# A change to a kernel

A Trainium2 kernel in Tile for eight cores. Each change is traced through the code before it is run; then its result is given, and at the end why.

## The inputs

From the reference program:

~~~python
kernel_name = 'mk_adj_resnorm_d2_adj_1024_f61994'
def setup_float32(seed: int = 0):
    np.random.seed(seed)
    _w = jnp.asarray
    def _rec_inputs():
        import jax
        import jax.numpy as jnp
        _gk = jax.random.key(0)
        x = -0.0002928 + 1 * jax.random.normal(jax.random.fold_in(_gk, 1), (2708, 1024), jnp.float32)
        _w = (1.0 + jnp.arange(2708, dtype=jnp.float32)) ** -0.5
        _w = _w / _w.mean()
        _pij = jnp.clip(0.0014771 * _w[:, None] * _w[None, :], 0.0, 1.0)
        _a = jax.random.uniform(jax.random.fold_in(_gk, 2), (2708, 2708)) < _pij
        _af = _a.astype(jnp.float32)
        adj = _af
        return x, adj
    x, adj = _rec_inputs()
    def _L0_gnn_setup():
        import jax, jax.numpy as jnp
        import numpy as np
        import math
        SENT_DIM = 1024
        N_SENT = 4096
        key = jax.random.key(0)
        ks = jax.random.split(key, 8)
        D = SENT_DIM
        s = 1.0 / math.sqrt(D)
        return {'sent_embed': jax.random.normal(ks[0], (N_SENT, D), dtype=jnp.float32), 'adj_tensor': jax.random.randint(ks[1], (N_SENT, N_SENT), 0, 2).astype(jnp.float32), 'W_q': jax.random.uniform(ks[2], (D, D), jnp.float32, -s, s), 'b_q': jax.random.uniform(ks[3], (D,), jnp.float32, -s, s), 'W_k': jax.random.uniform(ks[4], (D, D), jnp.float32, -s, s), 'b_k': jax.random.uniform(ks[5], (D,), jnp.float32, -s, s), 'W_v': jax.random.uniform(ks[6], (D, D), jnp.float32, -s, s), 'b_v': jax.random.uniform(ks[7], (D,), jnp.float32, -s, s)}
    _L0_gnn_all = _L0_gnn_setup()
    _L0_gnn_in = {k: v for k, v in _L0_gnn_all.items() if k in ('W_q', 'b_q', 'W_k', 'b_k', 'W_v', 'b_v', )}
    del _L0_gnn_all
    def _L1_gnn_setup():
        import jax, jax.numpy as jnp
        import numpy as np
        N = 8192
        IN_FEATURES = 1024
        OUT_FEATURES = 1024
        key = jax.random.key(0)
        k_x, k_adj, k_w, k_b = jax.random.split(key, 4)
        x = jax.random.normal(k_x, (N, IN_FEATURES), dtype=jnp.float32)
        adj = jax.random.uniform(k_adj, (N, N), dtype=jnp.float32)
        stdv = 1.0 / np.sqrt(OUT_FEATURES)
        weight = jax.random.uniform(k_w, (IN_FEATURES, OUT_FEATURES), dtype=jnp.float32, minval=-stdv, maxval=stdv)
        bias = jax.random.uniform(k_b, (OUT_FEATURES,), dtype=jnp.float32, minval=-stdv, maxval=stdv)
        return {'x': x, 'adj': adj, 'weight': weight, 'bias': bias}
    _L1_gnn_all = _L1_gnn_setup()
    _L1_gnn_in = {k: v for k, v in _L1_gnn_all.items() if k in ('weight', 'bias', )}
    del _L1_gnn_all
    return {
        "x": x,
        "adj": adj,
        "L0_gnn_W_q": _L0_gnn_in["W_q"],
        "L0_gnn_b_q": _L0_gnn_in["b_q"],
        "L0_gnn_W_k": _L0_gnn_in["W_k"],
        "L0_gnn_b_k": _L0_gnn_in["b_k"],
        "L0_gnn_W_v": _L0_gnn_in["W_v"],
        "L0_gnn_b_v": _L0_gnn_in["b_v"],
        "L1_gnn_weight": _L1_gnn_in["weight"],
        "L1_gnn_bias": _L1_gnn_in["bias"],
    }
def setup_inputs():
    return {k: jnp.asarray(v).astype(jnp.bfloat16) for k, v in setup_float32(0).items()}
~~~

## The kernel

This version passes the check below.

~~~python
import math
import concourse.bass as bass
from concourse import mybir
from concourse.libnrt import CoreAddress, get_dma_mask_from_physical, logical_to_physical_core_id
from concourse.masks import make_identity
FP = mybir.dt.float32
BF = mybir.dt.bfloat16
ALU = mybir.AluOpType
ACTF = mybir.ActivationFunctionType
N, D = 2708, 1024
GROUPS = [list(range(8))]
NI = 339
ROWS = [128, 128, 83]
FS = [8, 8, 5]
JT0 = [0, 8, 16]
NEG = 10000.0
def input_shard_spec():
    return {"L0_gnn_W_q": (None, ("core_a", "core_b")), "L0_gnn_W_k": (None, "hbm")}
def start_of(r):
    return 677 * (r // 2) + 338 * (r % 2)
def kernel(tc, ins, outs):
    with tc.manual_schedule():
        body(tc, ins, outs)
def body(tc, ins, outs):
    nc = tc.nc
    x, adj = ins["x"], ins["adj"]
    wq, bq = ins["L0_gnn_W_q"], ins["L0_gnn_b_q"]
    wk, bk = ins["L0_gnn_W_k"], ins["L0_gnn_b_k"]
    wv, bv = ins["L0_gnn_W_v"], ins["L0_gnn_b_v"]
    w1, b1 = ins["L1_gnn_weight"], ins["L1_gnn_bias"]
    out = outs[0]
    PE, V, A, G, SP = nc.tensor, nc.vector, nc.scalar, nc.gpsimd, nc.sync
    KB = 1024
    MW = 264
    with tc.sbuf_pool(name="arena", bufs=1) as ar, tc.psum_pool(name="ps", bufs=8) as pp:
        off = [0]
        def place(shape, dtype, name, at=None):
            size = 1
            for d in shape[1:]:
                size *= d
            size *= 4 if dtype == FP else 2
            size = (size + 31) // 32 * 32
            if at is None:
                at = off[0]
                off[0] += size
            return ar.tile(shape, dtype, name=name, offset=at)
        A0 = off[0]
        xT = place([128, 8, 2816], BF, "xT")
        x1g = place([128, 22, 1024], BF, "x1g", A0)
        B0 = off[0]
        xn = place([128, 22, 1024], BF, "xn")
        yg = place([128, 21, 1024], BF, "yg", B0)
        adjT = place([128, 22, 352], BF, "adjT")
        adjL = place([128, NI], BF, "adjL")
        C0 = off[0]
        off[0] += 33 * KB
        adjn = place([128, 3, N], BF, "adjn", C0)
        MG = [place([128, 8, MW], BF, f"MG{i}", C0 + 16256 + 4224 * i) for i in range(4)]
        s = place([128, 22, NI], FP, "s", C0)
        w_sb = place([128, 8, 1024], BF, "w_sb", C0)
        x1 = place([128, 3, 1024], BF, "x1", C0 + 16 * KB)
        BB = place([128, 1024], BF, "BB", C0 + 22 * KB)
        xb = [place([128, 1024], FP, f"xb{i}", C0 + 24 * KB + 4 * KB * i) for i in range(2)]
        D0 = off[0]
        off[0] += 16 * KB
        wk_sb = place([128, 8, 512], BF, "wk_sb", D0)
        WvT = place([128, 8, 1024], BF, "WvT", D0)
        E0 = off[0]
        off[0] += 15 * KB
        wq_sb = place([128, 8, 256], BF, "wq_sb", E0)
        mg_my = place([128, 4, MW], BF, "mg_my", E0 + 4 * KB)
        gf = place([128, 8], FP, "gf", E0 + 7 * KB)
        Rp = place([128, NI], FP, "Rp", E0 + 7 * KB + 64)
        wup = place([128, 512], BF, "wup", E0 + 9 * KB)
        eT = place([128, 22, NI], BF, "eT", E0)
        oT = place([128, 8, 83], BF, "oT", E0)
        yT = place([128, 8, 83], BF, "yT", E0 + 2 * KB)
        m32 = place([128, 32], FP, "m32", E0 + 10 * KB)
        comb = place([128, 128], BF, "comb", E0 + 14944)
        F0 = off[0]
        off[0] += 11 * KB
        xiT = place([128, 8, NI], BF, "xiT", F0)
        pT = place([128, 8, NI], BF, "pT", F0 + 5440)
        uT = place([128, 8, NI], BF, "uT", F0)
        zhl = [place([128, NI], BF, f"zhl{i}", F0 + 704 * i) for i in range(2)]
        tT = place([128, 8, NI], BF, "tT", F0 + 5440)
        X0 = off[0]
        xi = place([128, 3, 1024], BF, "xi")
        G0 = off[0]
        off[0] += 16 * KB
        adjc = place([128, 3, 768], BF, "adjc", G0)
        sb = [place([128, NI], BF, f"sb{i}", G0 + 4640 + 704 * i) for i in range(3)]
        Rb = place([128, NI], BF, "Rb", G0 + 4640 + 2112)
        Rhl = place([128, NI], BF, "Rhl", G0 + 7456)
        Rrow = place([128, NI], FP, "Rrow", G0 + 13 * KB)
        Rhi = place([128, NI], BF, "Rhi", G0 + 8 * KB)
        Rlo = place([128, NI], BF, "Rlo", G0 + 8 * KB + 704)
        mrow = [place([128, NI], FP, f"mrow{i}", G0 + 8 * KB + 1376 * i) for i in range(2)]
        fr = place([128, NI], FP, "fr", G0 + 8 * KB + 2752)
        fb = place([128, NI], BF, "fb", G0 + 8 * KB + 4128)
        rminP = place([128, NI], BF, "rminP", G0 + 8 * KB + 1408)
        mbc = place([128, 3, 128], BF, "mbc", G0 + 15 * KB)
        uP = place([128, 4, 512], FP, "uP", G0)
        h = [place([128, 1024], FP, f"h{i}", G0 + 4 * KB * i) for i in range(2)]
        yo = place([128, 3, 1024], BF, "yo", G0 + 8 * KB)
        BV = place([128, 1024], BF, "BV")
        idb = place([128, 128], BF, "idb")
        idf = place([128, 128], FP, "idf")
        onesb = place([128, 128], BF, "onesb")
        esum = [place([128, NI], FP, f"esum{i}", C0 + 30 * KB + 1376 * i) for i in range(2)]
        rmin = place([128, NI], BF, "rmin")
        esb = rmin
        bqs = place([128, 8], BF, "bqs")
        bks = place([128, 8], BF, "bks")
        bqk = place([128, 8], FP, "bqk")
        bqk1 = place([128, 1], FP, "bqk1")
        cT = place([128, 8], FP, "cT")
        dup = place([128, 1], FP, "dup")
        dup2 = place([128, 1], FP, "dup2")
        pick = place([128, 2], FP, "pick")
        mcol = place([128, 3], BF, "mcol")
        rinv = place([128, 3], FP, "rinv")
        st = place([128, 6, 5, 6], FP, "st")
        mv = place([128, 6, 2], FP, "mv")
        rstd = place([128, 6], FP, "rstd")
        nmr = place([128, 6], FP, "nmr")
        b1b = place([128, 8], BF, "b1b")
        b1c = place([128, 8], FP, "b1c")
        epsc = place([128, 1], FP, "epsc")
        tiny = place([128, 1], FP, "tiny")
        def bank(shape, dtype=FP):
            return pp.tile(shape, dtype, name="bank", tag="bank")
        m_scope = tc.collective(replica_groups=GROUPS, shared_outs=[m[:] for m in MG], sems=4)
        cc = m_scope.__enter__()
        wqr = wq.rearrange("(p t) d -> p t d", t=8)
        wkr = wk.rearrange("(p t) d -> p t d", t=8)
        for f in range(4):
            SP.dma_start(out=wq_sb[:, 2 * f : 2 * f + 2, :], in_=wqr[:, 2 * f : 2 * f + 2, :])
            A.dma_start(out=wk_sb[:, 2 * f : 2 * f + 2, :], in_=wkr[:, 2 * f : 2 * f + 2, :])
            if f == 1:
                SP.dma_start(out=bks[:], in_=bk.rearrange("(p t) -> p t", t=8))
                SP.dma_start(out=bqs[:], in_=bq.rearrange("(p t) -> p t", t=8))
        pid = nc.partition_id()
        sp_pid = SP.partition_id()
        base = 338 * pid + pid // 2
        SP.dma_start(out=xi[:, 0:2, :], in_=x[bass.ds(base, 256), :].rearrange("(k p) n -> p k n", k=2))
        SP.dma_start(out=xi[:83, 2, :], in_=x[bass.ds(base + 256, 83), :])
        V.memset(wup[:], 0.0)
        V.memset(epsc[:], 1e-5)
        A.activation(tiny[:], epsc[:], ACTF.Exp)
        b = bank([128, 512])
        for i in range(7):
            PE.matmul(b[:], lhsT=wup[:, :128], rhs=wup[:], start=True, stop=True)
        make_identity(nc, idb[:])
        make_identity(nc, idf[:])
        V.memset(onesb[:], 1.0)
        V.memset(mg_my[:, :, 256:], 0.0)
        V.memset(xn[:, 21, :], 0.0)
        V.memset(adjc[:, :2, 640:], 0.0)
        V.memset(adjc[:, 2, :], 0.0)
        idv = idf[:].rearrange("p (g c) -> p g c", g=4)
        V.tensor_reduce(out=dup[:], in_=idv[:, :, :24], axis=mybir.AxisListType.XY, op=ALU.add)
        V.tensor_reduce(out=dup2[:], in_=idv[:, :, 2:24:6], axis=mybir.AxisListType.XY, op=ALU.add)
        V.tensor_tensor(out=dup[:], in0=dup[:], in1=dup2[:], op=ALU.subtract)
        V.tensor_reduce(out=m32[:], in_=idf[:].rearrange("p (g c) -> p c g", g=4), axis=mybir.AxisListType.X, op=ALU.add)
        V.tensor_copy(comb[:].rearrange("p (g c) -> p g c", g=4), m32[:].unsqueeze(1).to_broadcast([128, 4, 32]))
        for q in range(2):
            V.tensor_reduce(out=pick[:, q : q + 1], in_=idv[:, :, q : q + 1], axis=mybir.AxisListType.XY, op=ALU.add)
        for r in range(8):
            G.dma_start(out=xn[3 * r : 3 * r + 3, 21, :], in_=x[start_of(r) + 336 : start_of(r) + 339, :])
        bm = [bank([128, 256]) for _ in range(4)]
        bg = [bank([128, 8]) for _ in range(2)]
        incs = []
        def m_mm(i, f):
            for t in (2 * f, 2 * f + 1):
                PE.matmul(
                    bm[i][:],
                    lhsT=wq_sb[:, t, 128 * (i // 2) : 128 * (i // 2) + 128],
                    rhs=wk_sb[:, t, 256 * (i % 2) : 256 * (i % 2) + 256],
                    start=t == 0,
                    stop=t == 7,
                )
        def g_mm(i, ts):
            for t in ts:
                PE.matmul(bg[i][:, 0:1], lhsT=wq_sb[:, t, 128 * i : 128 * i + 128], rhs=bks[:, t : t + 1], start=t == 0, stop=t == 7 and i == 0)
        def c_mm(ts):
            for t in ts:
                for q in range(4):
                    PE.matmul(
                        bg[1][:, 1 + q : 2 + q], lhsT=wk_sb[:, t, 128 * q : 128 * q + 128], rhs=bqs[:, t : t + 1], start=False, stop=t == 7 and q == 3
                    )
        def m_send(i):
            if i % 2 == 0:
                V.tensor_copy(mg_my[:, i, :128], bm[i][:, :128])
                A.copy(mg_my[:, i, 128:256], bm[i][:, 128:])
            else:
                A.copy(mg_my[:, i, :256], bm[i][:])
                V.tensor_copy(mg_my[:, i, 256 : 257 + 4 * (i // 2)], bg[i // 2][:, : 1 + 4 * (i // 2)])
            incs.append(cc.remote_dma_broadcast_einops(MG[i][:], mg_my[:, i, :], remote_sem=cc.sems[i], repeat="R p f -> S p R f"))
        for f in range(3):
            for i in range(4):
                m_mm(i, f)
        g_mm(0, range(6))
        m_mm(0, 3)
        m_send(0)
        m_mm(1, 3)
        g_mm(0, (6, 7))
        m_send(1)
        m_mm(2, 3)
        m_send(2)
        m_mm(3, 3)
        g_mm(1, range(8))
        c_mm(range(8))
        m_send(3)
        G.dma_start(out=adjn[:, 0, :], in_=adj[bass.ds(base, 128), :])
        G.dma_start(out=adjn[:, 1, :], in_=adj[bass.ds(base + 128, 128), :])
        G.dma_start(out=adjn[:83, 2, :], in_=adj[bass.ds(base + 256, 83), :])
        for i in range(4):
            cc.wait_inc(cc.sems[i], incs[i], acquire=[MG[i][:]])
        m_scope.__exit__(None, None, None)
        n_ev = [0]
        def evac(o, i):
            n_ev[0] += 1
            if n_ev[0] % 2:
                A.copy(o, i)
            else:
                V.tensor_copy(o, i)
        for k in range(3):
            w = ROWS[k]
            b = bank([128, 8, 128], BF)
            for dt in range(8):
                PE.transpose(b[:, dt, :w], xi[:w, k, dt * 128 : dt * 128 + 128], idb[:w, :w])
            A.copy(xiT[:, 0:3, k * 128 : k * 128 + w], b[:, 0:3, :w])
            V.tensor_copy(xiT[:, 3:8, k * 128 : k * 128 + w], b[:, 3:8, :w])
        V.tensor_tensor(out=bqk[:], in0=bqs[:], in1=bks[:], op=ALU.mult)
        V.reduce_sum(bqk1[:], bqk[:], axis=mybir.AxisListType.X)
        for r in range(8):
            a = start_of(r)
            if r == 6:
                for q in range(8):
                    c = start_of(q) + 256
                    SP.dma_start(out=xn[16 * q : 16 * q + 16, 16:21, :], in_=x[c : c + 80, :].rearrange("(a f) n -> a f n", f=5))
                SP.dma_start_transpose(out=xT[:, :, 2688:2720], in_=xn[:32, 21, :])
            SP.dma_start_transpose(out=xT[:, :, 256 * r : 256 * r + 256], in_=x[a : a + 256, :])
        SP.dma_start_transpose(out=xT[:, :, 2048:2176], in_=xn[:, 16, :])
        def regroup(k):
            w = ROWS[k]
            v = adjn[:w, k, :].rearrange("i (q m) -> i q m", q=4)
            o = adjc[:w, k, :640].rearrange("i (f q h a) -> i h q a f", f=5, q=4, h=2)
            ol = adjc[:w, k, 640:664].rearrange("i (q h c) -> i q h c", q=4, h=2)
            for hh in range(2):
                c0 = 338 * hh + 256
                V.tensor_copy(o[:, hh], v[:, :, c0 : c0 + 80].rearrange("i q (a f) -> i q a f", f=5))
                V.tensor_copy(ol[:, :, hh, :], v[:, :, c0 + 80 : c0 + 83])
            V.tensor_copy(
                adjc[:w, k, 672:768].rearrange("i (g c) -> i g c", g=3), adjc[:w, k, 640:672].unsqueeze(1).to_broadcast([w, 3, 32])
            )
        def trans_adj(k):
            w = ROWS[k]
            for g in range(2):
                jts = list(range(8 * g, 8 * g + 8))
                b = bank([128, 8, 128], BF)
                for jj, jt in enumerate(jts):
                    if jt < 16:
                        c0 = start_of(jt % 8) + 128 * (jt // 8)
                        blk = adjn[:w, k, c0 : c0 + 128]
                    else:
                        blk = adjc[:w, k, 128 * (jt - 16) : 128 * (jt - 16) + 128]
                    PE.transpose(b[:, jj, :w], blk, idb[:w, :w])
                n = len(jts)
                evac(adjT[:, jts[0] : jts[0] + n, 128 * k : 128 * k + w], b[:, :n, :w])
        bp = [bank([128, NI]) for _ in range(8)]
        DTS = [0, 1, 4, 5, 2, 3, 6, 7]
        for i in range(2):
            for z, dt in enumerate(DTS):
                mg = MG[2 * i + z // 4]
                for tt in range(4):
                    PE.matmul(
                        bp[dt][:],
                        lhsT=mg[:, 2 * tt + dt // 4, (dt % 2) * 128 : (dt % 2) * 128 + 128],
                        rhs=xiT[:, 2 * tt + i, :],
                        start=i == 0 and tt == 0,
                        stop=i == 1 and tt == 3,
                    )
            V.tensor_copy(gf[:, i::2], MG[2 * i + 1][:, 0::2, 256])
            for t in range(i, 8, 2):
                if t == 0:
                    V.tensor_scalar(out=Rp[:], in0=xiT[:, t, :], scalar1=gf[:, t : t + 1], scalar2=bqk1[:], op0=ALU.mult, op1=ALU.add)
                else:
                    o = Rb if t == 7 else Rp
                    V.scalar_tensor_tensor(out=o[:], in0=xiT[:, t, :], scalar=gf[:, t : t + 1], in1=Rp[:], op0=ALU.mult, op1=ALU.add)
            if i == 1:
                for hf in range(2):
                    V.tensor_copy(cT[:, 4 * hf : 4 * hf + 4], MG[3][:, hf, 257:261])
                for z, dt in enumerate(DTS):
                    if z in (1, 4):
                        V.tensor_scalar(out=pT[:, dt, :], in0=bp[dt][:], scalar1=cT[:, dt : dt + 1], scalar2=None, op0=ALU.add)
                    else:
                        A.activation(pT[:, dt, :], bp[dt][:], ACTF.Identity, bias=cT[:, dt : dt + 1])
                    if z >= 4:
                        if z < 6:
                            regroup(z - 4)
        b = bank([128, NI])
        PE.matmul(b[:], lhsT=onesb[:], rhs=Rb[:], start=True, stop=True)
        A.copy(Rrow[:], b[:])
        G.tensor_copy(Rhi[:], Rrow[:])
        G.tensor_tensor(out=Rlo[:], in0=Rrow[:], in1=Rhi[:], op=ALU.subtract)
        G.tensor_scalar(out=Rhl[:], in0=Rhi[:], scalar1=pick[:, 0:1], scalar2=None, op0=ALU.mult)
        G.tensor_scalar(out=Rlo[:], in0=Rlo[:], scalar1=pick[:, 1:2], scalar2=None, op0=ALU.mult)
        G.tensor_tensor(out=Rhl[:], in0=Rhl[:], in1=Rlo[:], op=ALU.add)
        regroup(2)
        for k in range(3):
            trans_adj(k)
        for k in range(3):
            w = (ROWS[k] + 15) // 16 * 16
            SP.dma_start_transpose(out=adjT[:, 16:21, 128 * k : 128 * k + w], in_=adjc[:w, k, :640])
        for f in range(1, 5):
            SP.dma_start_transpose(out=xT[:, :, 2048 + 128 * f : 2176 + 128 * f], in_=xn[:, 16 + f, :])
        for r in range(8):
            a = start_of(r)
            for k in range(2):
                SP.dma_start(out=xn[:, 8 * k + r, :], in_=x[a + 128 * k : a + 128 * k + 128, :])
        for g in range(1, 4):
            SP.dma_start(out=xn[32 * g : 32 * g + 24, 21, :], in_=xn[0:24, 21, :])
        for e in range(4):
            SP.dma_start_transpose(out=WvT[:, :, 256 * e : 256 * e + 256], in_=wv[256 * e : 256 * e + 256, :])
        SP.dma_start(out=BV[:], in_=bv[:].unsqueeze(0).to_broadcast([128, 1024]))
        b = bank([128, 340], BF)
        for k in range(3):
            w = ROWS[k]
            PE.transpose(b[:, k * 128 : k * 128 + w], adjc[:w, k, 640:], idb[:w, :w])
        V.tensor_copy(adjT[:, 21, :NI], b[:, :NI])
        V.tensor_scalar(out=adjL[:], in0=b[:, :NI], scalar1=dup[:], scalar2=None, op0=ALU.mult)
        SC = 1.0 / math.sqrt(D) / NEG
        order = [8 * k + r for r in range(8) for k in range(2)] + [16, 17, 18, 19, 20, 21]
        NP, NR = 10, 14
        def x_block(jt, dt):
            if jt < 16:
                c0 = 256 * (jt % 8) + 128 * (jt // 8)
                return xT[:, dt, c0 : c0 + 128]
            return xT[:, dt, 128 * jt : 128 * jt + 128]
        ZB = 6
        zb = [bank([128, NI]) for _ in range(ZB)]
        def z_mm(n):
            b = zb[n % ZB]
            if n in (NR, NR + 4):
                for g in range(4):
                    p = slice(32 * g, 32 * g + 32)
                    PE.matmul(zb[(n + g) % ZB][:], lhsT=onesb[p, :], rhs=Rhl[p, :], start=True, stop=False)
            if n == 21:
                for q in range(2):
                    PE.matmul(b[:], lhsT=comb[:], rhs=zhl[q][:], start=False, stop=q == 1)
                return
            for dt in range(8):
                PE.matmul(b[:], lhsT=x_block(order[n], dt), rhs=pT[:, dt, :], start=dt == 0 and n < NR, stop=dt == 7)
        def z_left():
            b = bank([128, NI])
            for q in range(2):
                for g in range(4):
                    PE.matmul(
                        b[32 * g : 32 * g + 32, :], lhsT=xT[:, 4 * q + g, 2688:2720], rhs=pT[:, 4 * q + g, :], start=q == 0, stop=q == 1
                    )
            A.copy(zhl[0][:], b[:])
            V.tensor_tensor(out=zhl[1][:], in0=b[:], in1=zhl[0][:], op=ALU.subtract)
        def z_min(n):
            o = rminP if n < NP else rmin
            if n == 0:
                V.tensor_copy(o[:], s[:, 0, :])
            else:
                prev = rminP if n <= NP else rmin
                V.tensor_tensor(out=o[:], in0=prev[:], in1=s[:, n, :] if n == 21 else sb[n % 3][:], op=ALU.min)
        def min_cols(m):
            b = bank([128, 3, 128], BF)
            for k in range(3):
                w = ROWS[k]
                PE.transpose(b[:w, k, :], m[:, k * 128 : k * 128 + w], idb[:])
            return b
        def min_bcast_in(b):
            V.tensor_reduce(out=mcol[:, 0:2], in_=b[:, 0:2, :], axis=mybir.AxisListType.X, op=ALU.min)
            V.tensor_reduce(out=mcol[:83, 2:3], in_=b[:83, 2, :], axis=mybir.AxisListType.X, op=ALU.min)
            V.tensor_copy(mbc[:, 0:2, :], mcol[:, 0:2].unsqueeze(2).to_broadcast([128, 2, 128]))
            V.tensor_copy(mbc[:83, 2, :], mcol[:83, 2:3].to_broadcast([83, 128]))
        def min_rows(o):
            b = bank([128, NI])
            for k in range(3):
                w = ROWS[k]
                PE.matmul(b[:, k * 128 : k * 128 + w], lhsT=mbc[:w, k, :], rhs=idb[:w, :w], start=True, stop=True)
            A.copy(o, b[:])
        def exps(n):
            A.activation(eT[:, n, :], s[:, n, :], ACTF.Exp, scale=-NEG)
        def esum_add(n):
            w = 32 if n == 21 else 128
            o = esum[0 if n < NP else 1]
            if n in (0, NP):
                G.tensor_copy(o[:], eT[:, n, :])
            else:
                G.tensor_tensor(out=o[:w], in0=o[:w], in1=eT[:w, n, :], op=ALU.add)
        def psub(n):
            G.tensor_tensor(out=s[:, n, :], in0=s[:, n, :], in1=mrow[0][:], op=ALU.subtract)
            if n > 0:
                exps(n - 1)
        nsub = 0
        z_mm(0)
        for n in range(22):
            if n < 21:
                z_mm(n + 1)
            if n == 10:
                z_left()
            if n == NP + 3:
                bt = min_cols(rminP)
            if n == NP + 5:
                min_rows(mrow[0][:])
            zs = zb[n % ZB][:]
            if n < NR:
                A.copy(s[:, n, :], zs)
                G.tensor_tensor(out=s[:, n, :], in0=s[:, n, :], in1=Rrow[:], op=ALU.add)
                zs = s[:, n, :]
            for q in [13, 14] if n == 15 else [n - 2 if n < 15 else n - 1]:
                if q > 0:
                    A.copy(sb[q % 3][:], s[:, q, :])
            V.scalar_tensor_tensor(out=s[:, n, :], in0=zs, scalar=SC, in1=adjT[:, order[n], :NI], op0=ALU.mult, op1=ALU.mult)
            for q in [13, 14] if n == 16 else [n - 3 if n < 16 else n - 2]:
                if q >= 0:
                    z_min(q)
            V.scalar_tensor_tensor(out=s[:, n, :], in0=s[:, n, :], scalar=0.0, in1=s[:, n, :], op0=ALU.is_equal, op1=ALU.subtract)
            if n == NP + 3:
                min_bcast_in(bt)
            if n >= NP + 5:
                for _ in range(2 if n % 2 == 1 else 1):
                    if nsub < NP:
                        psub(nsub)
                        nsub += 1
        z_min(20)
        z_min(21)
        while nsub < NP:
            psub(nsub)
            nsub += 1
        exps(NP - 1)
        for n in range(NP):
            esum_add(n)
        ub = [bank([128, 2, 256]) for _ in range(2)]
        QS = [21] + list(range(NP, 21))
        def u_mm(q, n):
            for hh in range(2):
                dt = 2 * q + hh
                PE.matmul(
                    ub[q][:, hh, :],
                    lhsT=xn[:, order[n], dt * 128 : dt * 128 + 128],
                    rhs=eT[:, n, :256],
                    start=n == 0 and hh == 0,
                    stop=n in (NP - 1, 20) and hh == 1,
                )
        def left_mm(bs, src, e, first):
            for hh in range(2):
                for q in range(4):
                    dt = 2 * q + hh
                    p = slice(32 * q, 32 * q + 32)
                    PE.matmul(bs[q][:, hh, :], lhsT=src[p, 21, dt * 128 : dt * 128 + 128], rhs=e[p], start=first and hh == 0, stop=False)
        def rescale(q):
            o = uP[:, q, :].rearrange("p (a i) -> p a i", a=2)
            V.tensor_tensor(out=o, in0=ub[q][:], in1=fr[:, :256].unsqueeze(1).to_broadcast([128, 2, 256]), op=ALU.mult)
        def sub_exp(n):
            V.tensor_tensor(out=s[:, n, :], in0=s[:, n, :], in1=mrow[1][:], op=ALU.subtract)
            exps(n)
            if n == 21:
                V.tensor_scalar(out=eT[:, n, :], in0=eT[:, n, :], scalar1=dup[:], scalar2=None, op0=ALU.mult)
        for n in range(NP):
            u_mm(0, n)
            u_mm(1, n)
            if n == 5:
                bt = min_cols(rmin)
                min_bcast_in(bt)
            if n == 8:
                min_rows(mrow[1][:])
                V.tensor_tensor(out=fr[:], in0=mrow[0][:], in1=mrow[1][:], op=ALU.subtract)
                A.activation(fr[:], fr[:], ACTF.Exp, scale=-NEG)
        for n in QS[:4]:
            sub_exp(n)
        V.tensor_copy(fb[:], fr[:])
        rescale(0)
        rescale(1)
        for n in QS[4:]:
            sub_exp(n)
        ub += [bank([128, 2, 256]) for _ in range(2)]
        for n in range(NP):
            u_mm(2, n)
            u_mm(3, n)
        rescale(2)
        rescale(3)
        ub = [bank([128, 2, 256]) for _ in range(4)]
        left_mm(ub, xn, eT[:, 21, :256], True)
        for q in range(4):
            for n in range(NP, 21):
                u_mm(q, n)
            o = uP[:, q, :].rearrange("p (a i) -> p a i", a=2)
            V.tensor_tensor(out=uT[:, 2 * q : 2 * q + 2, :256], in0=ub[q][:], in1=o, op=ALU.add)
        for c in range(0, NP, 4):
            w = min(4, NP - c)
            V.tensor_tensor(out=eT[:, c : c + w, :], in0=eT[:, c : c + w, :], in1=fb[:].unsqueeze(1).to_broadcast([128, w, NI]), op=ALU.mult)
        for n in range(NP, 22):
            esum_add(n)
        G.tensor_tensor(out=esum[0][:], in0=esum[0][:], in1=fr[:], op=ALU.mult)
        G.tensor_tensor(out=esb[:], in0=esum[0][:], in1=esum[1][:], op=ALU.add)
        A.activation(tiny[:], epsc[:], ACTF.Sqrt)
        SP.dma_start(out=w_sb[:], in_=w1.rearrange("(t p) e -> p t e", p=128))
        SP.dma_start(out=BB[:], in_=b1[:].unsqueeze(0).to_broadcast([128, 1024]))
        SP.dma_start(out=b1b[:], in_=b1.rearrange("(t p) -> p t", p=128))
        def sums():
            bsum = bank([128, 3])
            for k in range(3):
                w = ROWS[k]
                PE.matmul(bsum[:w, k : k + 1], lhsT=esb[:, 128 * k : 128 * k + w], rhs=onesb[:, 0:1], start=True, stop=True)
            V.reciprocal(rinv[:, 0:2], bsum[:, 0:2])
            V.reciprocal(rinv[:83, 2:3], bsum[:83, 2:3])
        def norm(hs, w, k, o, groups=2):
            m, r, nm = mv[:w, k, 0:1], rstd[:w, k : k + 1], nmr[:w, k : k + 1]
            V.bn_aggr(out=mv[:w, k, :], in_=st[:w, k, :groups, :])
            A.activation(r, mv[:w, k, 1:2], ACTF.Sqrt, bias=epsc[:w, :])
            V.reciprocal(r, r)
            V.tensor_scalar(out=nm, in0=m, scalar1=r, scalar2=-1.0, op0=ALU.mult, op1=ALU.mult)
            for z, (hk, c0, c1) in enumerate(hs):
                if z == 0:
                    A.activation(o[:, c0:c1], hk[:w, : c1 - c0], ACTF.Identity, scale=r, bias=nm)
                else:
                    V.tensor_scalar(out=o[:, c0:c1], in0=hk[:w, : c1 - c0], scalar1=m, scalar2=r, op0=ALU.subtract, op1=ALU.mult)
        def parts(k):
            if k < 2:
                return [(range(1, 4), 2 * k), (range(4, 8), 2 * k + 1)]
            return [(range(r, r + 1), r + 3) for r in range(1, 8)]
        def send_first(cc, k):
            w = ROWS[k]
            for arm in tc.SwitchCoreId([mybir.EngineType.Pool], n=128):
                me = arm.logical % 8
                if me == 0:
                    if k == 0:
                        cc.wait_entry_barrier(synchronizes=[])
                    for rs, sem in parts(k):
                        total = 0
                        for r in rs:
                            a = logical_to_physical_core_id(arm.logical + r, arm.node_id_4)
                            total += bin(get_dma_mask_from_physical(a, arm.pa.phys)).count("1")
                        cc.wait_inc(cc.sems[sem], total, acquire=[yg[:w, 7 * k + rs[0] - 1 : 7 * k + rs[-1], :]])
                    continue
                z = logical_to_physical_core_id(arm.logical - me, arm.node_id_4)
                to = CoreAddress.from_physical(z)
                cc.remote_dma(
                    yg[:w, 7 * k + me - 1, :],
                    yo[:w, k, :],
                    remote_sem=cc.sems[next(sem for rs, sem in parts(k) if me in rs)],
                    pid=to.pnc,
                    routing_id=to.rid,
                    dma_engine_mask=get_dma_mask_from_physical(arm.pa.phys, z),
                )
        def store(k):
            with tc.If(sp_pid == 0):
                for r in range(8):
                    src = yo[:, k, :] if r == 0 else yg[:, 7 * k + r - 1, :]
                    a = start_of(r) + 128 * k
                    if k < 2:
                        SP.dma_start(out=out[a : a + 128, :], in_=src)
                    else:
                        n = 82 + r % 2
                        SP.dma_start(out=out[a : a + n, :], in_=src[:n, :])
        def send(cc, dst, src, k):
            if k < 2:
                o = dst[:, 8 * k : 8 * k + 8, :]
                inc = cc.remote_dma_broadcast_einops(o, src[:, k, :], remote_sem=cc.sems[k], repeat="R p n -> S p R n")
                acq = [o]
            else:
                o = dst[:, 16:21, :]
                inc = cc.remote_dma_broadcast_einops(
                    o, src[:80, k, :], remote_sem=cc.sems[k], repeat="R (a f) n -> S (R a) f n", sizes={"a": 16}
                )
                acq = [o]
                for g in range(4):
                    ol = dst[32 * g : 32 * g + 24, 21, :]
                    inc += cc.remote_dma_broadcast_einops(ol, src[80:83, k, :], remote_sem=cc.sems[k], repeat="R c n -> S (R c) n")
                    acq.append(ol)
            cc.wait_inc(cc.sems[k], inc, acquire=acq)
        V.tensor_copy(b1c[:], b1b[:])
        def t_mm(q, jt):
            for hh in range(2):
                dt = 2 * q + hh
                PE.matmul(
                    tb[q][:, hh, :],
                    lhsT=x1g[:, jt, dt * 128 : dt * 128 + 128],
                    rhs=adjT[:, jt, :256],
                    start=jt == 0 and hh == 0,
                    stop=jt == 20 and hh == 1,
                )
        G.memset(x1g[:, 21, :], 0.0)
        with tc.collective(replica_groups=GROUPS, shared_outs=[x1g[:]], sems=3) as cc:
            for k in range(3):
                w, i0 = ROWS[k], 128 * k
                if k == 2:
                    bs = [bank([128, 2, 83]) for _ in range(4)]
                    left_mm(bs, xn, eT[:, 21, 256:], True)
                    for q in range(4):
                        for n in range(21):
                            for hh in range(2):
                                dt = 2 * q + hh
                                PE.matmul(
                                    bs[q][:, hh, :],
                                    lhsT=xn[:, order[n], dt * 128 : dt * 128 + 128],
                                    rhs=eT[:, n, 256:],
                                    start=False,
                                    stop=n == 20 and hh == 1,
                                )
                        V.tensor_copy(uT[:, 2 * q : 2 * q + 2, 256:], bs[q][:])
                hk = h[k % 2]
                if k < 2:
                    bo = [bank([128, 512]) for _ in range(2)]
                    for dts in (range(6), range(6, 8)):
                        for n2 in range(2):
                            for dt in dts:
                                PE.matmul(
                                    bo[n2][:], lhsT=uT[:, dt, i0 : i0 + w], rhs=WvT[:, dt, 512 * n2 : 512 * n2 + 512], start=dt == 0, stop=dt == 7
                                )
                    if k == 0:
                        sums()
                    src = [t[:] for t in bo]
                else:
                    bo = [bank([128, 4, 83]) for _ in range(2)]
                    for eh in range(2):
                        for dts in (range(6), range(6, 8)):
                            for eb in range(4 * eh, 4 * eh + 4):
                                for dt in dts:
                                    PE.matmul(
                                        bo[eh][:, eb % 4, :],
                                        lhsT=WvT[:, dt, 128 * eb : 128 * eb + 128],
                                        rhs=uT[:, dt, 256:],
                                        start=dt == 0 and eb % 4 == 0,
                                        stop=dt == 7 and eb % 4 == 3,
                                    )
                    A.copy(oT[:, 0:4, :], bo[0][:])
                    V.tensor_copy(oT[:, 4:8, :], bo[1][:])
                    tb = [bank([128, 2, 256]) for _ in range(4)]
                    for q in range(4):
                        t_mm(q, 0)
                    bt = bank([128, 1024], BF)
                    for eb in range(8):
                        PE.transpose(bt[:83, 128 * eb : 128 * eb + 128], oT[:, eb, :], idb[:])
                    src = [bt[:, 512 * n2 : 512 * n2 + 512] for n2 in range(2)]
                for n2 in range(2):
                    c0 = n2 * 512
                    hh = hk[:w, c0 : c0 + 512]
                    V.scalar_tensor_tensor(out=hh, in0=src[n2][:w], scalar=rinv[:w, k : k + 1], in1=BV[:w, c0 : c0 + 512], op0=ALU.mult, op1=ALU.add)
                    V.scalar_tensor_tensor(out=hh, in0=hh, scalar=0.0, in1=xi[:w, k, c0 : c0 + 512], op0=ALU.max, op1=ALU.add)
                    V.bn_stats(out=st[:w, k, n2, :], in_=hh)
                norm([(hk, 0, 1024)], w, k, x1[:w, k, :])
                send(cc, x1g, x1, k)
                if k < 2:
                    G.tensor_tensor(out=xb[k][:w, :], in0=x1[:w, k, :], in1=BB[:w, :], op=ALU.add)
        with tc.collective(replica_groups=GROUPS, shared_outs=[yg[:]], sems=11) as cc:
            for jt in range(1, 16):
                for q in range(4):
                    t_mm(q, jt)
            left_mm(tb, x1g, adjL[:, :256], False)
            for q in range(4):
                for jt in range(16, 21):
                    t_mm(q, jt)
                evac(tT[:, 2 * q : 2 * q + 2, :256], tb[q][:])
            for k in range(3):
                w, i0 = ROWS[k], 128 * k
                if k == 2:
                    bs = [bank([128, 2, 83]) for _ in range(4)]
                    left_mm(bs, x1g, adjL[:, 256:], True)
                    for q in range(4):
                        for jt in range(21):
                            for hh in range(2):
                                dt = 2 * q + hh
                                PE.matmul(
                                    bs[q][:, hh, :],
                                    lhsT=x1g[:, jt, dt * 128 : dt * 128 + 128],
                                    rhs=adjT[:, jt, 256:NI],
                                    start=False,
                                    stop=jt == 20 and hh == 1,
                                )
                        evac(tT[:, 2 * q : 2 * q + 2, 256:], bs[q][:])
                if k < 2:
                    hk = h[k][:]
                    for g in range(2):
                        c0, c1 = 512 * g, 512 * g + 512
                        b = bank([128, 512])
                        for dt in range(8):
                            PE.matmul(b[:], lhsT=tT[:, dt, i0 : i0 + w], rhs=w_sb[:, dt, c0:c1], start=dt == 0, stop=dt == 7)
                        V.tensor_tensor(out=hk[:, c0:c1], in0=b[:], in1=xb[k][:, c0:c1], op=ALU.add)
                        V.bn_stats(out=st[:, 3 + k, g, :], in_=hk[:, c0:c1])
                    norm([(hk, 0, 1024)], w, 3 + k, yo[:, k, :], 2)
                else:
                    yb = [bank([128, 83]) for _ in range(5)]
                    zt = [bank([128, 512], BF), bank([128, 384], BF), bank([128, 128], BF)]
                    def y_x1(eb):
                        PE.matmul(yb[eb % 5][:], lhsT=x1[:83, 2, 128 * eb : 128 * eb + 128], rhs=idb[:83, :83], start=True, stop=False)
                    def y_mm(eb):
                        for dt in range(8):
                            PE.matmul(yb[eb % 5][:], lhsT=w_sb[:, dt, 128 * eb : 128 * eb + 128], rhs=tT[:, dt, 256:], start=False, stop=dt == 7)
                        A.activation(yT[:, eb, :], yb[eb % 5][:], ACTF.Identity, bias=b1c[:, eb : eb + 1])
                    def y_trans(eb):
                        z, c = (0, eb) if eb < 4 else (1, eb - 4) if eb < 7 else (2, 0)
                        PE.transpose(zt[z][:83, 128 * c : 128 * c + 128], yT[:, eb, :], idb[:])
                        if eb in (3, 6, 7):
                            V.bn_stats(out=st[:83, 5, z, :], in_=zt[z][:83, :])
                    for eb in range(5):
                        y_x1(eb)
                    for eb in range(8):
                        if eb >= 5:
                            y_x1(eb)
                        y_mm(eb)
                        if eb >= 2:
                            y_trans(eb - 2)
                    y_trans(6)
                    y_trans(7)
                    norm([(zt[0], 0, 512), (zt[1], 512, 896), (zt[2], 896, 1024)], 83, 5, yo[:83, 2, :], 3)
                send_first(cc, k)
                store(k)
~~~

## The check

Each version is built for the chip and then run in the instruction-level simulator with its race detector on. The run must end, and the outputs must be finite and agree with the reference within bounds. A version can fail by a data race, a semaphore race, a deadlock, NaN or inf, wrong values, a read of memory that it has not written, or a refusal by the build. The simulator fills memory that was never written with NaN and refuses most reads of bytes that still belong to an earlier tile. Tile gives a tile its slot at its first write; tiles of one tag take their slots in the order in which the code first writes them, while other ready work may be reordered; a deadlock over slots is found when the kernel is built.

## Change 1, to the kernel above

~~~diff
--- before.py
+++ after.py
@@ -194,7 +194,8 @@
                 V.tensor_copy(mg_my[:, i, :128], bm[i][:, :128])
                 A.copy(mg_my[:, i, 128:256], bm[i][:, 128:])
             else:
-                A.copy(mg_my[:, i, :256], bm[i][:])
+                if i == 1:
+                    A.copy(mg_my[:, i, :256], bm[i][:])
                 V.tensor_copy(mg_my[:, i, 256 : 257 + 4 * (i // 2)], bg[i // 2][:, : 1 + 4 * (i // 2)])
             incs.append(cc.remote_dma_broadcast_einops(MG[i][:], mg_my[:, i, :], remote_sem=cc.sems[i], repeat="R p f -> S p R f"))
         for f in range(3):
@@ -209,6 +210,15 @@
         m_mm(2, 3)
         m_send(2)
         m_mm(3, 3)
+        A.copy(mg_my[:, 3, :256], bm[3][:])
+        for k in range(3):
+            w = ROWS[k]
+            for hf in range(2):
+                b = bank([128, 4, 128], BF)
+                for dt in range(4):
+                    c = 512 * hf + 128 * dt
+                    PE.transpose(b[:, dt, :w], xi[:w, k, c : c + 128], idb[:w, :w])
+                (A.copy if hf == 0 else V.tensor_copy)(xiT[:, 4 * hf : 4 * hf + 4, k * 128 : k * 128 + w], b[:, :, :w])
         g_mm(1, range(8))
         c_mm(range(8))
         m_send(3)
@@ -225,13 +235,6 @@
                 A.copy(o, i)
             else:
                 V.tensor_copy(o, i)
-        for k in range(3):
-            w = ROWS[k]
-            b = bank([128, 8, 128], BF)
-            for dt in range(8):
-                PE.transpose(b[:, dt, :w], xi[:w, k, dt * 128 : dt * 128 + 128], idb[:w, :w])
-            A.copy(xiT[:, 0:3, k * 128 : k * 128 + w], b[:, 0:3, :w])
-            V.tensor_copy(xiT[:, 3:8, k * 128 : k * 128 + w], b[:, 3:8, :w])
         V.tensor_tensor(out=bqk[:], in0=bqs[:], in1=bks[:], op=ALU.mult)
         V.reduce_sum(bqk1[:], bqk[:], axis=mybir.AxisListType.X)
         for r in range(8):
@@ -515,9 +518,13 @@
         def norm(hs, w, k, o, groups=2):
             m, r, nm = mv[:w, k, 0:1], rstd[:w, k : k + 1], nmr[:w, k : k + 1]
             V.bn_aggr(out=mv[:w, k, :], in_=st[:w, k, :groups, :])
-            A.activation(r, mv[:w, k, 1:2], ACTF.Sqrt, bias=epsc[:w, :])
-            V.reciprocal(r, r)
-            V.tensor_scalar(out=nm, in0=m, scalar1=r, scalar2=-1.0, op0=ALU.mult, op1=ALU.mult)
+            if k % 3 == 2:
+                G.tensor_scalar(out=r, in0=mv[:w, k, 1:2], scalar1=1e-5, scalar2=-0.5, op0=ALU.add, op1=ALU.pow)
+                G.tensor_scalar(out=nm, in0=m, scalar1=r, scalar2=-1.0, op0=ALU.mult, op1=ALU.mult)
+            else:
+                A.activation(r, mv[:w, k, 1:2], ACTF.Sqrt, bias=epsc[:w, :])
+                V.reciprocal(r, r)
+                V.tensor_scalar(out=nm, in0=m, scalar1=r, scalar2=-1.0, op0=ALU.mult, op1=ALU.mult)
             for z, (hk, c0, c1) in enumerate(hs):
                 if z == 0:
                     A.activation(o[:, c0:c1], hk[:w, : c1 - c0], ACTF.Identity, scale=r, bias=nm)
@@ -526,7 +533,7 @@
         def parts(k):
             if k < 2:
                 return [(range(1, 4), 2 * k), (range(4, 8), 2 * k + 1)]
-            return [(range(r, r + 1), r + 3) for r in range(1, 8)]
+            return [(range(r, r + 1), r + 3) for r in (1, 2, 4, 3, 5, 6, 7)]
         def send_first(cc, k):
             w = ROWS[k]
             for arm in tc.SwitchCoreId([mybir.EngineType.Pool], n=128):
@@ -553,7 +560,7 @@
                 )
         def store(k):
             with tc.If(sp_pid == 0):
-                for r in range(8):
+                for r in (0, 1, 2, 4, 3, 5, 6, 7) if k == 2 else range(8):
                     src = yo[:, k, :] if r == 0 else yg[:, 7 * k + r - 1, :]
                     a = start_of(r) + 128 * k
                     if k < 2:
~~~

### Trace

**Step 1. Hunks in order.**
- `m_send`: the `A.copy` of `bm[i]` now runs only for `i == 1`. It touches `mg_my[:, 3, :256]` and `bm[3]`.
- After `m_mm(3, 3)`: that copy by hand, then six `[128, 4, 128]` BF tiles of tag `bank`, 24 transposes of `xi`, and six evacuations into `xiT`. All of it precedes `g_mm(1, ...)`.
- The old three-tile transpose block after `m_scope.__exit__` is gone.
- `norm`: for `k % 3 == 2`, `r` and `nm` come from two GpSimd `tensor_scalar` instructions, the first with add then `pow`.
- `parts(2)`: the list order becomes 1, 2, 4, 3, 5, 6, 7.
- `store`: the loop order for `k == 2` becomes 0, 1, 2, 4, 3, 5, 6, 7.

**Step 2. Is `mg_my[:, 3, :]` still complete at its send?** The calls are `m_send(0)`, `(1)`, `(2)`, `(3)`. For i = 1 the guard holds and the copy runs. For i = 3 it is skipped, but `A.copy(mg_my[:, 3, :256], bm[3][:])` stands directly after `m_mm(3, 3)`, whose t = 7 has `stop`. Columns 256:261 come from `V.tensor_copy(mg_my[:, i, 256 : 257 + 4 * (i // 2)], ...)`, and 261:264 from the earlier memset `V.memset(mg_my[:, :, 256:], 0.0)`. All 264 columns have a writer before `remote_dma_broadcast_einops`, and Tile orders the broadcast behind both engines.

**Step 3. Can the six new bank tiles starve?** The tag has 8 slots, and a tile takes its slot at its first write.
- Warm-up `b` takes one and is done after seven matmuls.
- `bm[0..3]` take four in the `f` loop, and `bg[0]` takes one in `g_mm(0, range(6))`. That makes six.
- `bg[1]` is created early but is first written by `g_mm(1, range(8))`, after the transposes, so it holds nothing yet.

At the first new tile, the last readers of `bm[0]`, `bm[1]`, `bg[0]` and `bm[2]` lie in `m_send(0..2)`, and that of `bm[3]` is the moved copy. All precede the new block in program order. Moving that copy matters: left in `m_send(3)`, it would keep `bm[3]` live across the block, though even that leaves seven slots.

Each new tile's only reader is the copy right after its transposes, so tile six can reuse an earlier slot. `bg[1]` then takes a free one. `bp` later needs eight slots. The last reader of `bg[1]` is in `m_send(3)`, before them. No slot waits on a later instruction.

**Step 4. Does the moved `bg[1]` group keep its accumulation bits?** `g_mm(1)` starts with `start` at t = 0 on column 0, which clears the bank's bits. `c_mm` then writes columns 1 to 4 with `start=False`, overwriting at t = 0 and adding after. The Trainium skill's PSUM page says that clearing covers the whole 2 KiB bank on the written quadrants, so bits left by an earlier tile in a reused slot do no harm. No transpose goes into `bg[1]`'s own bank between these matmuls, because the loop ends before `g_mm(1)`.

**Step 5. Are the transposes' sources and destinations right?**
- For hf = 0, dt = 0..3, c = 0..384. For hf = 1, c = 512..896. Together these are the same eight blocks, written to `xiT[:, 0:4]` and `[:, 4:8]`.
- k = 0 and 1 have w = 128, columns 0:128 and 128:256. k = 2 has w = 83, columns 256:339 = NI.
- `xi` is loaded by the two SP DMAs above (`xi[:83, 2, :]` for the last block), and the read stops at row 83. `idb` is made by `make_identity` above.
- With w = 83 the odd 2-byte count zeroes a half-word after element 82. Block stride is 128 elements, so that is column 83 of the same block, which `b[:, :, :w]` does not read.

Each tile is read by one engine, A for hf = 0 and V for hf = 1, where the old code had both engines read one bank.

**Step 6. Does the early write of `xiT` hit something else at F0?** `xiT` is 8·339·2 = 5424 bytes from F0, and `pT` begins at F0 + 5440. `uT` and `zhl` share F0 but are first written after the projection. The MG buffers and `adjn` are in C0. Nothing lives at F0 at the new position. The removed block carried no wait of its own: `cc.wait_inc` acquires MG alone, which the `bp` matmuls still follow.

**Step 7. Are the new GpSimd operands legal and correct?** `norm` is called with k = 0, 1, 2 and 3, 4, 5, so the branch takes 2 and 5. `mv`, `rstd` and `nmr` are FP tiles in SBUF, `[83, 1]` from partition 0, so the PSUM ban on this engine is not met. The arithmetic is (var + 1e-5)^-0.5, equal to the reciprocal of the Sqrt with bias `epsc`. Then nm = m·r·(−1), as before.

The second instruction reads `r` written by the first. Consecutive Pool instructions are no barrier between cores, but each partition of `r` is read by the core that wrote it, and Tile adds any needed wait. Whether `pow` is accepted on this engine the Trainium skill does not say; no printed line refuses it.

**Step 8. Can GpSimd be stuck when these run?** In layer 0, Pool has passed `cc.wait_inc` for k = 0 and 1; each needs only the other cores' sends of that same k. In layer 1, core 0 waits for pieces k = 0 and 1 before its norm 5. Other cores send those without waiting on core 0's k = 2. Only delay results, with no cycle.

**Step 9. Do the reordered waits still pair?** In `parts(2)` each r keeps semaphore r + 3, that is 4..10 of 11. The sender with me = 4 finds 7, and core 0 waits on 7 acquiring `yg[:w, 17:18]`, which is 14 + 4 − 1. The same holds for me = 3: semaphore 6, slot 16. The `store` iterable parses as a conditional expression, covers all eight r, and each source is `yg[:, 14 + r - 1]` (`yo[:, k, :]` for r = 0) with `n = 82 + r % 2`. Output rows stay disjoint: an even core ends at row 338, where the odd one begins.

**Step 10. Weighing.** No trace reached a fault. The riskiest access is the early use of six `bank` tiles between `bm` and `bg[1]`, closed by the moved `A.copy(mg_my[:, 3, :256], bm[3][:])` and by `bg[1]`'s first write coming later. What remains open is acceptance of `pow` on GpSimd, an ordinary ALU operation on fp32 SBUF operands. The version is expected to pass.

Verdict before the run: it passes the check (chance of passing: 87 in 100).

### Result

The version was refused by the build.

~~~text
AssertionError: tensor_scalar on nc.gpsimd: op0=add and op1=pow must each be one of bypass, add, subtract, mult, max, min, is_equal, is_gt, is_ge, is_le, is_lt, the Pool engine's TENSOR_SCALAR op set (neuron-cc: NCC_IXCG966 "Instruction engine check failed (Pool)"; a bit-vector op pair is a Vector-engine-only form there, NCC_IBIR766). not_equal and the bit-vector ops run on nc.vector.tensor_scalar; divide, pow, mod and abs_max on neither engine's tensor_scalar
~~~

## Trying a fix

The message refuses a `tensor_scalar` on `nc.gpsimd` whose op0 is add and op1 is pow. The only such line is the one the change adds to `norm`: `G.tensor_scalar(out=r, in0=mv[:w, k, 1:2], scalar1=1e-5, scalar2=-0.5, op0=ALU.add, op1=ALU.pow)`, reached first at k = 2 and again at k = 5. Add is in the listed Pool set and pow is not. Steps 7 and 10 left that acceptance open. The message excludes pow from the Vector engine's `tensor_scalar` too, so changing `G` to `V` would not help. A repair has to produce (var + 1e-5)^-0.5 from accepted instructions: the Sqrt activation with bias `epsc`, then `V.reciprocal`, as the other branch does. The following GpSimd line for `nm` uses mult twice, which is listed, so it stays. No other printed line uses pow.

~~~diff
--- before.py
+++ after.py
@@ -520,5 +520,6 @@
             V.bn_aggr(out=mv[:w, k, :], in_=st[:w, k, :groups, :])
             if k % 3 == 2:
-                G.tensor_scalar(out=r, in0=mv[:w, k, 1:2], scalar1=1e-5, scalar2=-0.5, op0=ALU.add, op1=ALU.pow)
+                A.activation(r, mv[:w, k, 1:2], ACTF.Sqrt, bias=epsc[:w, :])
+                V.reciprocal(r, r)
                 G.tensor_scalar(out=nm, in0=m, scalar1=r, scalar2=-1.0, op0=ALU.mult, op1=ALU.mult)
             else:
~~~

Both new lines already run in the other branch with the same operand shapes, and in the passing kernel at w = 83. Only `nm` stays on GpSimd: three fp32 SBUF operands of 83 rows and the accepted pair mult, mult. It now reads `r` from VectorE, a dependency that Tile orders. No tile or semaphore count changes. What remains is a fault hidden by the build refusal, in the early transposes or in the reordered waits, and the trace of both holds. Chance of passing: 90 in 100.

The patched version passed the check.

The run confirms that the patched version passes; it was not run on a chip. The patch cures the fault for the check: no `tensor_scalar` with `pow` is left, and (var + 1e-5)^-0.5 is still formed. It gives up one part of the change, as `r` for k = 2 and 5 comes from ScalarE and VectorE again; only `nm` stays on GpSimd. The forecast's "the trace of both holds" is too wide: step 9's "core 0 waits on 7" is false, though its pairing holds. The forecast's "with the same operand shapes" is inexact: the other branch runs with 128 rows, and only the passing kernel ran the two lines with 83.

## Why change 1 failed

The rule that decides comes from the message: the builder checks both ops of a GpSimd `tensor_scalar` against the set for that form. The message names the two ops and nothing of the operands' dtype, memory or shape. Before the change, `norm` formed the inverse root for every k with `ACTF.Sqrt` and `V.reciprocal`, and each `G.tensor_scalar` used only `ALU.mult`, so no line met the refusal.

On a chip. The build refuses this version, so no program exists and nothing reaches a chip.

The trace in hindsight. Step 7 went wrong. It checked dtype, memory, shape and arithmetic, then left the acceptance of `pow` with the remark that "no printed line refuses it", and step 10 carried it as "an ordinary ALU operation". Legality was thus assumed from silence, although the operation was new to this kernel. The printed code gave a warning: every other `G.tensor_scalar` uses `ALU.mult`, and `pow` appears nowhere before the change. That shows an untried form, though not the refusal itself; the list is in the message alone.

Step 3 holds on the count of slots. Step 8's claim that core 0 "waits for pieces k = 0 and 1 before its norm 5" is false: `cc.wait_inc` by default only declares a count, and later accesses of the acquired buffers wait. Step 8's "Pool has passed `cc.wait_inc`" for layer 0 and step 9's "core 0 waits on 7" are false for the same reason: Pool executes no wait there. On each core that core's later accesses of the acquired `x1g` slices wait, and for the `yg` slices core 0's later accesses do. The finding of no cycle and the pairing of the semaphores are unaffected, and the patched version passed with both reorderings and the early transposes in place.

To carry over. When a change puts an ALU operation into a `tensor_scalar` on GpSimd, check each of `op0` and `op1` against that engine's set for that instruction form; `pow` is refused there, and on VectorE's `tensor_scalar` too.
